# Deferring the second layer's weight load and hi/lo split past the opening phase of the two-layer group-norm/tanh kernel

A Trainium2 kernel in raw Bass, reviewed for correctness before it was run.

## The reference

~~~python
import numpy as np
import jax
import jax.numpy as jnp
def _softmax(x, axis=-1):
    return jax.nn.softmax(x, axis=axis)
def _gelu(x):
    return jax.nn.gelu(x, approximate=True)
def _silu(x):
    return jax.nn.silu(x)
def _sigmoid(x):
    return jax.nn.sigmoid(x)
def _layernorm(x, axis=-1, eps=1e-5):
    m = jnp.mean(x, axis=axis, keepdims=True)
    v = jnp.var(x, axis=axis, keepdims=True)
    return (x - m) / jnp.sqrt(v + eps)
def _scatter_add(tgt, idx, src, axis=0):
    return tgt.at[idx].add(src)
def _segment_sum(src, seg, n):
    return jax.ops.segment_sum(src, seg, n)
kernel_name = 'mk_conv_preact_d2_conv_nhwc512_5986df'
def setup_inputs(seed: int = 0):
    np.random.seed(seed)
    _w = jnp.asarray
    def _rec_inputs():
        import jax
        import jax.numpy as jnp
        _gk = jax.random.key(seed)
        x = -0.000125 + 0.9999 * jax.random.normal(jax.random.fold_in(_gk, 1), (8, 64, 128, 512), jnp.float32)
        return x
    x = _rec_inputs()
    def _L0_conv_setup():
        import jax, jax.numpy as jnp
        import numpy as np
        B, T1, T2, D, O = (8, 64, 128, 512, 512)
        key = jax.random.key(seed)
        k1, k2, k3 = jax.random.split(key, 3)
        X = jax.random.normal(k1, (B, T1, T2, D), dtype=jnp.float32)
        W = jax.random.normal(k2, (D, O), dtype=jnp.float32) * (1.0 / np.sqrt(D))
        b = jax.random.normal(k3, (O,), dtype=jnp.float32) * 0.01
        return {'X': X, 'W': W, 'b': b}
    _L0_conv_all = _L0_conv_setup()
    _L0_conv_in = {k: v for k, v in _L0_conv_all.items() if k in ('W', 'b', )}
    del _L0_conv_all
    def _L1_conv_setup():
        import jax, jax.numpy as jnp
        import numpy as np
        B, T1, T2, D, O = (8, 64, 128, 512, 512)
        key = jax.random.key(seed)
        k1, k2, k3 = jax.random.split(key, 3)
        X = jax.random.normal(k1, (B, T1, T2, D), dtype=jnp.float32)
        W = jax.random.normal(k2, (D, O), dtype=jnp.float32) * (1.0 / np.sqrt(D))
        b = jax.random.normal(k3, (O,), dtype=jnp.float32) * 0.01
        return {'X': X, 'W': W, 'b': b}
    _L1_conv_all = _L1_conv_setup()
    _L1_conv_in = {k: v for k, v in _L1_conv_all.items() if k in ('W', 'b', )}
    del _L1_conv_all
    return {
        "x": x,
        "L0_conv_W": _L0_conv_in["W"],
        "L0_conv_b": _L0_conv_in["b"],
        "L1_conv_W": _L1_conv_in["W"],
        "L1_conv_b": _L1_conv_in["b"],
    }
def reference(x, L0_conv_W, L0_conv_b, L1_conv_W, L1_conv_b):
    import jax
    import jax.numpy as jnp
    def _L0_conv_ref(X, W, b):
        import jax, jax.numpy as jnp
        import numpy as np
        B, T1, T2, D, O = (8, 64, 128, 512, 512)
        return jnp.tanh(jnp.einsum('btsd,do->btso', X, W) + b)
    def _L1_conv_ref(X, W, b):
        import jax, jax.numpy as jnp
        import numpy as np
        B, T1, T2, D, O = (8, 64, 128, 512, 512)
        return jnp.tanh(jnp.einsum('btsd,do->btso', X, W) + b)
    def _gn(v, G=32, eps=1e-5):
        B_, H_, W_, C_ = v.shape
        g = v.reshape(B_, H_, W_, G, C_ // G)
        m = jnp.mean(g, axis=(1, 2, 4), keepdims=True)
        s = jnp.var(g, axis=(1, 2, 4), keepdims=True)
        return ((g - m) / jnp.sqrt(s + eps)).reshape(v.shape)
    def _ln_c(v, eps=1e-6):
        m = jnp.mean(v, axis=-1, keepdims=True)
        s = jnp.var(v, axis=-1, keepdims=True)
        return (v - m) / jnp.sqrt(s + eps)
    def _ln_t(v, eps=1e-5):
        m = jnp.mean(v, axis=-1, keepdims=True)
        s = jnp.var(v, axis=-1, keepdims=True)
        return (v - m) / jnp.sqrt(s + eps)
    def _to_tokens(v):
        B_, H_, W_, C_ = v.shape
        return v.reshape(B_, H_ * W_, C_)
    def _from_tokens(t, like):
        return t.reshape(like.shape)
    x = x + _L0_conv_ref(_gn(x), L0_conv_W, L0_conv_b)
    x = x + _L1_conv_ref(_gn(x), L1_conv_W, L1_conv_b)
    return x
_drawn_inputs = setup_inputs
def setup_inputs(seed=0):
    import zlib
    import numpy as np
    out = dict(_drawn_inputs(seed))
    spreads = {}
    factors = {'L0_conv_b': 8.0, 'L1_conv_b': 8.0}
    for name, (base, spread) in spreads.items():
        noise = np.random.default_rng([zlib.crc32(name.encode()), seed]).standard_normal(out[name].shape)
        drawn = base * np.exp(spread * noise) if base else spread * noise
        out[name] = jnp.asarray(drawn.astype(out[name].dtype))
    for name, factor in factors.items():
        out[name] = (out[name] * factor).astype(out[name].dtype)
    return out
~~~

## The kernel before

This version passed the check below.

~~~python
from contextlib import ExitStack
import concourse.bass as bass
from concourse import mybir
F32 = mybir.dt.float32
F32R = mybir.dt.float32r
ALU = mybir.AluOpType
ACT = mybir.ActivationFunctionType
P = 128
IMAGES, HEIGHT, WIDTH, CHANNELS = 8, 64, 128, 512
GROUPS = 32
PER_GROUP = CHANNELS // GROUPS
EPS = 1e-5
LAYERS = 2
TOKENS = HEIGHT * WIDTH
KT = CHANNELS // P
CHUNK = 512
CHUNKS = TOKENS // CHUNK
UNITS = LAYERS * CHUNKS
LAST = CHUNKS - 1
STEPS = KT * KT
Q = 32
QUADS = P // Q
BLOCKS = CHUNK // Q
AT_EARLY = 4
AT_L1 = (8, 13, 17, 22)
AT_IN = (8, 13, 17, 22)
THREES = CHUNKS // 3
FIRST_TURNED = KT * (THREES + 1)
BN = 6
EARLY = CHUNKS - 2
BASE = 1
def preact_conv_stack(nc, x, w0, b0, w1, b1, out):
    def quads(a):
        return a.rearrange("n h w c -> n (h w) c").rearrange("n (j b i) (q d) -> n j q i b d", b=BLOCKS, i=Q, q=QUADS)
    x_quads, out_quads = quads(x), quads(out)
    x_tokens = x[0].rearrange("h w c -> (h w) c").rearrange("(j g p) c -> j p g c", g=KT, p=P)
    with ExitStack() as ctx:
        def sb(name, shape, dt=F32):
            return ctx.enter_context(nc.sbuf_tensor(name, shape, dt))
        def psum(name, shape):
            return ctx.enter_context(nc.psum_tensor(name, shape, F32))
        def sem(name):
            return ctx.enter_context(nc.semaphore(name))
        ring = sb("ring", [P, CHUNKS, KT, CHUNK])
        w_hi = sb("w_hi", [P, LAYERS, KT, CHANNELS], F32R)
        w_lo = sb("w_lo", [P, LAYERS, KT, CHANNELS], F32R)
        x_hi = sb("x_hi", [P, KT, CHUNK], F32R)
        x_lo = sb("x_lo", [P, KT, CHUNK], F32R)
        xn = sb("xn", [P, 2, CHUNK])
        th = sb("th", [P, KT, CHUNK])
        rows_in = sb("rows_in", [P, 2, BLOCKS, KT, Q])
        rows_out = sb("rows_out", [P, 2, BLOCKS, KT, Q])
        bias = sb("bias", [P, LAYERS, KT])
        group_mean = sb("group_mean", [P, P])
        stats = sb("stats", [P, KT, (CHUNKS + 1) * BN])
        early_agg = sb("early_agg", [P, KT, 2])
        minus_early = sb("minus_early", [P, KT])
        agg = sb("agg", [P, KT, 2])
        channel_var = sb("channel_var", [P, KT])
        moments = sb("moments", [P, KT, 2])
        minus_drift = sb("minus_drift", [P, KT])
        minus_mean = sb("minus_mean", [P, KT])
        var_eps = sb("var_eps", [P, KT])
        power = sb("power", [P, 1])
        rstd = sb("rstd", [P, KT])
        shift = sb("shift", [P, KT])
        scratch = rows_out[:, 0].rearrange("p b k i -> p (b k i)").rearrange("p (k c) -> p k c", k=KT)
        tile_rows = [a.rearrange("p (g c) -> p g c", g=KT)
                     for a in (rows_out[:, 1].rearrange("p b k i -> p (b k i)"),
                               ring[:, LAST].rearrange("p k t -> p (k t)"))]
        identity = xn[:, 0, 0:P]
        w_raw = [th[:, :, :], scratch]
        acc = [[psum(f"acc{h}{o}", [P, CHUNK]) for o in range(KT)] for h in range(2)]
        early_sums = acc[0][KT - 1]
        moment_sums = acc[1][0]
        filled = sem("filled")
        identity_ready = sem("identity_ready")
        consts = sem("consts")
        w_come = [sem(f"w_come{l}") for l in range(LAYERS)]
        bias_come = sem("bias_come")
        w_high = sem("w_high")
        w_split = sem("w_split")
        rows_come = [sem(f"rows_come{i}") for i in range(2)]
        stored = [sem(f"stored{i}") for i in range(2)]
        dve_rows_come = [sem(f"dve_rows_come{i}") for i in range(2)]
        pe_rows_come = [sem(f"pe_rows_come{i}") for i in range(4)]
        reordered = sem("reordered")
        transposed = sem("transposed")
        copied_in = sem("copied_in")
        turned_in = sem("turned_in")
        staged = sem("staged")
        turned_out = sem("turned_out")
        xn_ready = sem("xn_ready")
        hi_ready = sem("hi_ready")
        lo_ready = sem("lo_ready")
        steps_done = sem("steps_done")
        tanh_done = sem("tanh_done")
        added = sem("added")
        agg_ready = sem("agg_ready")
        parts_ready = sem("parts_ready")
        moments_ready = sem("moments_ready")
        moments_done = sem("moments_done")
        drift_kept = sem("drift_kept")
        var_ready = sem("var_ready")
        mean_ready = sem("mean_ready")
        early_ready = sem("early_ready")
        early_done = sem("early_done")
        early_kept = sem("early_kept")
        rstd_ready = sem("rstd_ready")
        shift_ready = sem("shift_ready")
        def used(u, k, by_output):
            return STEPS * u + ((KT - 1) * KT + k + 1 if by_output else KT * (k + 1))
        def summed(u, o, by_output):
            return STEPS * u + (KT * (o + 1) if by_output else (KT - 1) * KT + o + 1)
        def tanhs(u, o):
            return KT * (u + 1) + o + 1
        def loads(n, c):
            return CHUNKS // 2 * (n - 1) + c // 2 + 1 + (n if c % 2 == 0 else 0)
        def turns(n, c, k):
            return FIRST_TURNED + KT * (CHUNKS * (n - 1) + c) + k + 1
        def copies(m, k):
            return KT * (m + 2) + k + 1
        def pe_chunk(m):
            return 3 * (m // 2) + 1 + m % 2
        def w_parts(l, q):
            raw = w_raw[l].rearrange("p k (q o i) -> p q k o i", q=QUADS, i=Q)[:, q]
            hi, lo = (w[:, l].rearrange("p k (o q i) -> p q k o i", q=QUADS, i=Q)[:, q] for w in (w_hi, w_lo))
            return raw, hi, lo
        block = ctx.enter_context(nc.Block())
        @block.sync
        def _(sp):
            def load_half(n, c, half):
                for q in range(QUADS):
                    sp.dma_start(rows_in[Q * q:Q * q + Q, half].rearrange("i b k d -> i b (k d)"),
                                 x_quads[n, c, q]).then_inc(rows_come[half], 16)
            def load(n, c, half):
                sp.wait_ge(turned_in, turns(n, c - 2, KT - 1))
                load_half(n, c, half)
            def load_for_dve(j):
                if j > 1:
                    sp.wait_ge(turned_in, KT * (j - 1))
                for q in range(QUADS):
                    sp.dma_start(rows_in[Q * q:Q * q + Q, j % 2].rearrange("i b k d -> i b (k d)"),
                                 x_quads[0, 3 * j, q]).then_inc(dve_rows_come[j % 2], 16)
            def load_for_pe(m):
                if m > 3:
                    sp.wait_ge(reordered, KT * (m - 3))
                c = pe_chunk(m)
                sp.dma_start(ring[:, c], x_tokens[c]).then_inc(pe_rows_come[m % 4], 16)
            def load_w(l, w, b):
                w_quads = w.rearrange("(q k i) o -> q i k o", q=QUADS, i=Q)
                b_quads = b.rearrange("(q k i) -> q i k", q=QUADS, i=Q)
                for q in range(QUADS):
                    sp.dma_start(w_raw[l][Q * q:Q * q + Q], w_quads[q]).then_inc(w_come[l], 16)
                    with nc.allow_non_contiguous_dma(reason="one bias value per partition"):
                        sp.dma_start(bias[Q * q:Q * q + Q, l, :], b_quads[q]).then_inc(bias_come, 16)
            def store(n, c, half):
                sp.wait_ge(turned_out, BASE + KT * (CHUNKS * n + c + 1))
                for q in range(QUADS):
                    sp.dma_start(out_quads[n, c, q], rows_out[Q * q:Q * q + Q, half]
                                 .rearrange("i b k d -> i b (k d)")).then_inc(stored[half], 16)
            def load_last_early(n, first=False):
                sp.wait_ge(turned_in, FIRST_TURNED if first else turns(n - 1, LAST - 1, KT - 1))
                load_half(n, LAST, 0)
            def exchange(n, more=True):
                sp.wait_ge(staged, KT * (n + 1))
                load_half(n + 1, 0, 0)
                load(n + 1, 1, 1)
                with sp.Fori(0, CHUNKS // 2 - 1) as pair:
                    for h in range(2):
                        store(n, 2 * pair + h, h)
                        load(n + 1, 2 * pair + h + 2, h)
                store(n, LAST - 1, 0)
                if more:
                    load_last_early(n + 2)
                store(n, LAST, 1)
            for h in range(2):
                sp.sem_inc(stored[h], BASE)
            load_for_dve(0)
            for j in range(THREES):
                load_for_pe(2 * j)
                load_for_dve(j + 1)
                load_for_pe(2 * j + 1)
                if j == 1:
                    load_w(0, w0, b0)
                    load_w(1, w1, b1)
            load_last_early(1, first=True)
            with sp.Fori(0, IMAGES - 2) as n:
                exchange(n)
            exchange(IMAGES - 2, False)
            with sp.Fori(0, CHUNKS // 2) as pair:
                for h in range(2):
                    store(IMAGES - 1, 2 * pair + h, h)
            for h in range(2):
                sp.wait_ge(stored[h], BASE + 16 * QUADS * IMAGES * CHUNKS // 2)
        @block.gpsimd
        def _(pool):
            pool.memset(identity, 1.0).then_inc(filled, 1)
            pool.memset(group_mean[:, :], 1.0 / PER_GROUP).then_inc(filled, 1)
            pool.memset(power[:, :], -0.5).then_inc(consts, 1)
            pool.wait_ge(filled, 1)
            pool.affine_select(out=identity, in_=identity, compare_op=ALU.is_equal, fill=0.0, base=0,
                               pattern=[[-1, P]], channel_multiplier=1).then_inc(identity_ready, 1)
            pool.wait_ge(filled, 2)
            blocks = group_mean[:, :].rearrange("p (g i) -> p g i", i=PER_GROUP)
            pool.affine_select(out=blocks, in_=blocks, compare_op=ALU.is_ge, fill=0.0, base=0,
                               pattern=[[-PER_GROUP, P // PER_GROUP], [0, PER_GROUP]],
                               channel_multiplier=1).then_inc(filled, 1)
            pool.wait_ge(filled, 3)
            pool.affine_select(out=blocks, in_=blocks, compare_op=ALU.is_ge, fill=0.0, base=PER_GROUP - 1,
                               pattern=[[PER_GROUP, P // PER_GROUP], [0, PER_GROUP]],
                               channel_multiplier=-1).then_inc(consts, 1)
            pool.wait_ge(consts, 1)
            for l in range(LAYERS):
                for q in range(QUADS):
                    raw, hi, lo = w_parts(l, q)
                    pool.wait_ge(w_high, QUADS * l + q + 1)
                    pool.tensor_tensor(lo, raw, hi.bitcast(F32), ALU.subtract).then_inc(w_split, 1)
            def scale_and_shift(stage, k):
                pool.wait_ge(var_ready, KT * stage + k + 1)
                pool.tensor_tensor(rstd[:, k:k + 1], var_eps[:, k:k + 1], power[:, :], ALU.pow)\
                    .then_inc(rstd_ready, 1)
                pool.wait_ge(rstd_ready, KT * stage + k + 1)
                pool.wait_ge(mean_ready, KT * stage + k + 1)
                pool.tensor_tensor(shift[:, k:k + 1], minus_mean[:, k:k + 1], rstd[:, k:k + 1], ALU.mult)\
                    .then_inc(shift_ready, 1)
            def add(u, chunk, o):
                pool.wait_ge(tanh_done, tanhs(u, o))
                pool.tensor_tensor(th[:, o], ring[:, chunk, o], th[:, o], ALU.add).then_inc(added, 1)
            def image(n, more):
                for k in range(KT):
                    scale_and_shift(LAYERS * n + 1, k)
                u = UNITS * n + CHUNKS
                with pool.Fori(0, LAST) as c:
                    for o in range(KT):
                        add(u + c, c, o)
                for o in range(KT):
                    if more and o == KT - 1:
                        scale_and_shift(LAYERS * (n + 1), o)
                    add(u + LAST, LAST, o)
                    if more and o < KT - 1:
                        scale_and_shift(LAYERS * (n + 1), o)
            for k in range(KT):
                scale_and_shift(0, k)
            with pool.Fori(0, IMAGES - 1) as n:
                image(n, True)
            image(IMAGES - 1, False)
        @block.tensor
        def _(pe):
            def step(u, layer, by_output, h, s, first=False):
                o, k = divmod(s, KT) if by_output else (s % KT, s // KT)
                bank = acc[h][o][:, :]
                if o == 0:
                    pe.wait_ge(lo_ready, KT * u + k + 1)
                if k == 0 and not first:
                    pe.wait_ge(tanh_done, tanhs(u - 2, o))
                cols = slice(o * P, (o + 1) * P)
                pe.matmul(bank, w_lo[:, layer, k, cols], x_hi[:, k], start=(k == 0), stop=False)
                pe.matmul(bank, w_hi[:, layer, k, cols], x_lo[:, k], start=False, stop=False)
                pe.matmul(bank, w_hi[:, layer, k, cols], x_hi[:, k], start=False,
                          stop=(k == KT - 1)).then_inc(steps_done, 1)
            def early_means(stage, last=None):
                pe.wait_ge(early_ready, KT * stage + KT)
                if last is not None:
                    pe.wait_ge(tanh_done, tanhs(last - 1, KT - 1))
                pe.matmul(early_sums[:, 0:KT], group_mean[:, :], early_agg[:, :, 0], start=True, stop=True)\
                    .then_inc(early_done, 1)
            def group_moments(stage, k, last=None):
                pe.wait_ge(moments_ready, KT * stage + k + 1)
                if k:
                    pe.wait_ge(var_ready, KT * stage + k)
                elif last is not None:
                    pe.wait_ge(tanh_done, tanhs(last, 0))
                pe.matmul(moment_sums[:, 2 * k:2 * k + 2], group_mean[:, :], moments[:, k], start=True, stop=True)\
                    .then_inc(moments_done, 1)
            def unit(u, layer, by_output, h, between, first=False):
                for s in range(STEPS):
                    step(u, layer, by_output, h, s, first)
                    for what, *args in between.get(s, ()):
                        what(*args)
            def middle(n, layer):
                with pe.Fori(0, CHUNKS // 2 - 1) as pair:
                    for i in range(2):
                        j = 2 * pair + i + 1
                        unit(UNITS * n + CHUNKS * layer + j, layer, False, 1 - i, {})
            def layer0_first(n, first=False):
                stage = LAYERS * n
                if first:
                    between = {2: [(group_moments, 0, 2)], 6: [(group_moments, 0, 3)]}
                else:
                    between = {AT_IN[2] - STEPS: [(group_moments, stage, 2)], AT_IN[3] - STEPS: [(group_moments, stage, 3)]}
                unit(UNITS * n, 0, False, 0, between, first)
            def layer0_rest(n):
                middle(n, 0)
                stage = LAYERS * n + 1
                u = UNITS * n + LAST
                unit(u, 0, True, 1,
                     {AT_EARLY: [(early_means, stage, u)], AT_L1[0]: [(group_moments, stage, 0, u)],
                      AT_L1[1]: [(group_moments, stage, 1)]})
            def layer1(n, incoming):
                stage = LAYERS * n + 1
                unit(UNITS * n + CHUNKS, 1, False, 0,
                     {AT_L1[2] - STEPS: [(group_moments, stage, 2)], AT_L1[3] - STEPS: [(group_moments, stage, 3)]})
                middle(n, 1)
                u = UNITS * n + CHUNKS + LAST
                between = {}
                if incoming:
                    stage = LAYERS * (n + 1)
                    between = {AT_EARLY: [(early_means, stage, u)], AT_IN[0]: [(group_moments, stage, 0, u)],
                               AT_IN[1]: [(group_moments, stage, 1)]}
                unit(u, 1, True, 1, between)
            def transpose_chunk(m, i):
                pe.wait_ge(reordered, KT * (m + 1))
                for k in range(KT):
                    pe.wait_ge(copied_in, copies(m - 2, k))
                    for g in range(KT):
                        done = pe.transpose(acc[i][k][:, P * g:P * g + P], tile_rows[i][:, g, P * k:P * k + P],
                                            identity)
                    done.then_inc(transposed, 1)
            pe.wait_ge(identity_ready, 1)
            with pe.Fori(0, THREES) as j:
                for i in range(2):
                    transpose_chunk(2 * j + i, i)
            pe.wait_ge(copied_in, copies(2 * THREES - 1, KT - 1))
            pe.wait_ge(consts, 2)
            early_means(0)
            group_moments(0, 0)
            group_moments(0, 1)
            pe.wait_ge(w_split, LAYERS * QUADS)
            layer0_first(0, first=True)
            with pe.Fori(0, IMAGES - 1) as n:
                layer0_rest(n)
                layer1(n, True)
                layer0_first(n + 1)
            layer0_rest(IMAGES - 1)
            layer1(IMAGES - 1, False)
        @block.scalar
        def _(act):
            def normalize(u, chunk, k, first=False):
                if not first:
                    act.wait_ge(lo_ready, KT * u + k - 1)
                act.activation(xn[:, k % 2], ring[:, chunk, k], ACT.Identity, bias=shift[:, k:k + 1],
                               scale=rstd[:, k:k + 1]).then_inc(xn_ready, 1)
            def normalize_first(u, stage, k, first=False):
                act.wait_ge(shift_ready, KT * stage + k + 1)
                normalize(u, 0, k, first)
            def high(u, k, by_output, first=False):
                act.wait_ge(xn_ready, KT * u + k + 1)
                if not first:
                    act.wait_ge(steps_done, used(u - 1, k, by_output))
                act.activation(x_hi[:, k], xn[:, k % 2], ACT.Copy).then_inc(hi_ready, 1)
            def squash(u, n, layer, chunk, h, o, by_output, behind):
                act.wait_ge(steps_done, summed(u, o, by_output))
                if behind == 0:
                    act.wait_ge(added, KT * (u - 1) + o + 1)
                elif behind == 1:
                    act.wait_ge(turned_out, BASE + KT * (CHUNKS * n + chunk - 1) + o + 1)
                act.activation(th[:, o], acc[h][o][:, :], ACT.Tanh, bias=bias[:, layer, o:o + 1])\
                    .then_inc(tanh_done, 1)
            def prepare(u, chunk):
                normalize(u, chunk, 0)
                normalize(u, chunk, 1)
                high(u, 0, False)
                high(u, 1, False)
                normalize(u, chunk, 2)
                high(u, 2, False)
            def squash_all(u, n, layer, chunk, next_chunk, h, behind):
                for o in range(KT):
                    if o == 1:
                        normalize(u + 1, next_chunk, KT - 1)
                    if o == KT - 1:
                        high(u + 1, KT - 1, False)
                    squash(u, n, layer, chunk, h, o, False, behind)
            def middle(n, layer):
                with act.Fori(0, CHUNKS // 2 - 1) as pair:
                    for i in range(2):
                        c = 2 * pair + i + 1
                        u = UNITS * n + CHUNKS * layer + c
                        prepare(u + 1, c + 1)
                        squash_all(u, n, layer, c, c + 1, 1 - i, layer)
            def first_unit(u, n, layer, first=False):
                high(u, KT - 1, True, first)
                prepare(u + 1, 1)
                squash_all(u, n, layer, 0, 1, 0, None if first else 1 - layer)
            def layer0_rest(n):
                middle(n, 0)
                u, stage = UNITS * n + LAST, LAYERS * n + 1
                squash(u, n, 0, LAST, 1, 0, True, 0)
                squash(u, n, 0, LAST, 1, 1, True, 0)
                normalize_first(u + 1, stage, 0)
                squash(u, n, 0, LAST, 1, 2, True, 0)
                high(u + 1, 0, True)
                normalize_first(u + 1, stage, 1)
                squash(u, n, 0, LAST, 1, 3, True, 0)
                high(u + 1, 1, True)
                normalize_first(u + 1, stage, 2)
                high(u + 1, 2, True)
                normalize_first(u + 1, stage, 3)
            def layer1(n, incoming):
                first_unit(UNITS * n + CHUNKS, n, 1)
                middle(n, 1)
                u, stage = UNITS * n + CHUNKS + LAST, LAYERS * (n + 1)
                if not incoming:
                    for o in range(KT):
                        squash(u, n, 1, LAST, 1, o, True, 1)
                    return
                squash(u, n, 1, LAST, 1, 0, True, 1)
                squash(u, n, 1, LAST, 1, 1, True, 1)
                normalize_first(u + 1, stage, 0)
                high(u + 1, 0, True)
                squash(u, n, 1, LAST, 1, 2, True, 1)
                normalize_first(u + 1, stage, 1)
                high(u + 1, 1, True)
                normalize_first(u + 1, stage, 2)
                high(u + 1, 2, True)
                normalize_first(u + 1, stage, 3)
                squash(u, n, 1, LAST, 1, 3, True, 1)
            def reorder(m):
                act.wait_ge(pe_rows_come[m % 4], 16 * (m // 4 + 1))
                rows = ring[:, pe_chunk(m)]
                for g in range(KT):
                    act.activation(tile_rows[m % 2][:, g].rearrange("p (k q d) -> p k q d", k=KT, q=QUADS),
                                   rows[:, g].rearrange("p (q k d) -> p k q d", k=KT, q=QUADS),
                                   ACT.Copy).then_inc(reordered, 1)
            def copy_in(m):
                for k in range(KT):
                    act.wait_ge(transposed, KT * m + k + 1)
                    act.activation(ring[:, pe_chunk(m), k], acc[m % 2][k][:, :], ACT.Copy).then_inc(copied_in, 1)
            act.sem_inc(tanh_done, KT)
            act.sem_inc(copied_in, 2 * KT)
            reorder(0)
            for m in range(4):
                reorder(m + 1)
                copy_in(m)
            act.wait_ge(bias_come, 16 * LAYERS * QUADS)
            for l in range(LAYERS):
                act.wait_ge(w_come[l], 16 * QUADS)
                for q in range(QUADS):
                    raw, hi, _ = w_parts(l, q)
                    act.activation(hi, raw, ACT.Copy).then_inc(w_high, 1)
            for m in range(4, 2 * THREES):
                if m + 1 < 2 * THREES:
                    reorder(m + 1)
                copy_in(m)
            for k in range(KT):
                normalize_first(0, 0, k, first=(k < 2))
                if k < KT - 1:
                    high(0, k, True, first=True)
            first_unit(0, 0, 0, first=True)
            with act.Fori(0, IMAGES - 1) as n:
                layer0_rest(n)
                layer1(n, True)
                first_unit(UNITS * (n + 1), n + 1, 0)
            layer0_rest(IMAGES - 1)
            layer1(IMAGES - 1, False)
        @block.vector
        def _(dve):
            def low(u, k):
                dve.wait_ge(hi_ready, KT * u + k + 1)
                dve.tensor_tensor(x_lo[:, k], xn[:, k % 2], x_hi[:, k].bitcast(F32), ALU.subtract)\
                    .then_inc(lo_ready, 1)
            def add(u, chunk, o):
                dve.wait_ge(tanh_done, tanhs(u, o))
                dve.tensor_tensor(ring[:, chunk, o], ring[:, chunk, o], th[:, o], ALU.add).then_inc(added, 1)
            def turn_out(u, n, chunk, half, o):
                dve.wait_ge(added, KT * u + o + 1)
                if o == 0:
                    dve.wait_ge(stored[half], BASE + 8 * QUADS * (CHUNKS * n + chunk - half))
                dve.transpose(rows_out[:, half, :, o, :], th[:, o].rearrange("p (b i) -> p b i", i=Q))\
                    .then_inc(turned_out, 1)
            def stats_of_sum(u, chunk, o):
                dve.wait_ge(added, KT * u + o + 1)
                dve.bn_stats(stats[:, o, bass.ds(chunk * BN, BN)], ring[:, chunk, o])
            def turn_in(n, chunk, half, k):
                if k == 0:
                    dve.wait_ge(rows_come[half], 16 * QUADS * loads(n, chunk))
                dve.wait_ge(added, KT * (UNITS * (n - 1) + CHUNKS + chunk) + k + 1)
                dve.transpose(ring[:, chunk, k].rearrange("p (b i) -> p b i", i=Q), rows_in[:, half, :, k, :])\
                    .then_inc(turned_in, 1)
            def stats_of_input(n, chunk, k):
                dve.wait_ge(turned_in, turns(n, chunk, k))
                dve.bn_stats(stats[:, k, bass.ds((chunk + 1) * BN, BN)], ring[:, chunk, k])
            def first_turn_in(chunk):
                j = chunk // 3
                dve.wait_ge(dve_rows_come[j % 2], 16 * QUADS * (j // 2 + 1))
                if chunk == LAST:
                    dve.wait_ge(transposed, KT * 2 * THREES)
                dve.transpose(ring[:, chunk].rearrange("p k (b i) -> p k b i", i=Q),
                              rows_in[:, j % 2].rearrange("p b k i -> p k b i")).then_inc(turned_in, KT)
            def first_stats(chunk, k):
                j, i = divmod(chunk, 3)
                if i:
                    dve.wait_ge(copied_in, copies(2 * j + i - 1, k))
                else:
                    dve.wait_ge(turned_in, KT * j + k + 1)
                dve.bn_stats(stats[:, k, (chunk + 1) * BN:(chunk + 2) * BN], ring[:, chunk, k])
            def stage_last(n):
                dve.wait_ge(rows_come[0], 16 * QUADS * (loads(n, 0) - 1))
                dve.wait_ge(stored[0], BASE + 8 * QUADS * CHUNKS * (n - 1))
                for k in range(KT):
                    dve.transpose(scratch[:, k].rearrange("p (b i) -> p b i", i=Q), rows_in[:, 0, :, k, :])\
                        .then_inc(staged, 1)
                for k in range(KT):
                    dve.wait_ge(staged, KT * (n - 1) + k + 1)
                    dve.bn_stats(stats[:, k, CHUNKS * BN:(CHUNKS + 1) * BN], scratch[:, k])
            def aggregate_early(base):
                dve.drain()
                for k in range(KT):
                    dve.bn_aggr(early_agg[:, k], stats[:, k, base * BN:(base + EARLY) * BN]).then_inc(early_ready, 1)
            def keep_early(stage):
                dve.wait_ge(early_done, stage + 1)
                dve.tensor_scalar(minus_early[:, :], early_sums[:, 0:KT], -1.0, None, ALU.mult)\
                    .then_inc(early_kept, 1)
            def channel_moments(stage, k, base):
                dve.drain()
                dve.bn_aggr(agg[:, k], stats[:, k, base * BN:(base + CHUNKS) * BN]).then_inc(agg_ready, 1)
                if k == 0:
                    dve.wait_ge(early_kept, stage + 1)
                dve.wait_ge(agg_ready, KT * stage + k + 1)
                dve.tensor_tensor(moments[:, k, 0:1], agg[:, k, 0:1], minus_early[:, k:k + 1], ALU.add)\
                    .then_inc(parts_ready, 1)
                dve.tensor_scalar(channel_var[:, k:k + 1], agg[:, k, 1:2], EPS, None, ALU.add)\
                    .then_inc(parts_ready, 1)
                dve.wait_ge(parts_ready, 2 * (KT * stage + k + 1))
                dve.scalar_tensor_tensor(moments[:, k, 1:2], moments[:, k, 0:1], moments[:, k, 0:1],
                                         channel_var[:, k:k + 1], ALU.mult, ALU.add).then_inc(moments_ready, 1)
            def group_variance(stage, k):
                dve.wait_ge(moments_done, KT * stage + k + 1)
                dve.tensor_scalar(minus_drift[:, k:k + 1], moment_sums[:, 2 * k:2 * k + 1], -1.0, None, ALU.mult)\
                    .then_inc(drift_kept, 1)
                dve.wait_ge(drift_kept, KT * stage + k + 1)
                dve.scalar_tensor_tensor(var_eps[:, k:k + 1], minus_drift[:, k:k + 1], moment_sums[:, 2 * k:2 * k + 1],
                                         moment_sums[:, 2 * k + 1:2 * k + 2], ALU.mult, ALU.add).then_inc(var_ready, 1)
                dve.tensor_tensor(minus_mean[:, k:k + 1], minus_drift[:, k:k + 1], minus_early[:, k:k + 1], ALU.add)\
                    .then_inc(mean_ready, 1)
            def first_unit(u, n, layer, first=False):
                low(u, KT - 1)
                if layer == 0 and not first:
                    for o in range(KT):
                        turn_out(u - 1, n - 1, LAST, 1, o)
                        turn_in(n, LAST, 1, o)
                        if o:
                            low(u + 1, o - 1)
                else:
                    for k in range(KT - 1):
                        low(u + 1, k)
            def layer0_middle(n, begin, end):
                with dve.Fori(begin, end) as pair:
                    for i in range(2):
                        c = 2 * pair + i + 1
                        u = UNITS * n + c
                        add(u - 1, c - 1, 0)
                        add(u - 1, c - 1, 1)
                        low(u, KT - 1)
                        add(u - 1, c - 1, 2)
                        add(u - 1, c - 1, 3)
                        stats_of_sum(u - 1, c - 1, 0)
                        stats_of_sum(u - 1, c - 1, 1)
                        low(u + 1, 0)
                        stats_of_sum(u - 1, c - 1, 2)
                        stats_of_sum(u - 1, c - 1, 3)
                        low(u + 1, 1)
                        low(u + 1, 2)
            def layer0_rest(n, incoming):
                half = (CHUNKS // 2 - 1) // 2
                layer0_middle(n, 0, half)
                if incoming:
                    stage_last(n + 1)
                layer0_middle(n, half, CHUNKS // 2 - 1)
                u, stage = UNITS * n + LAST, LAYERS * n + 1
                aggregate_early(0)
                add(u - 1, LAST - 1, 0)
                stats_of_sum(u - 1, LAST - 1, 0)
                add(u - 1, LAST - 1, 1)
                low(u, KT - 1)
                add(u - 1, LAST - 1, 2)
                add(u - 1, LAST - 1, 3)
                keep_early(stage)
                add(u, LAST, 0)
                stats_of_sum(u, LAST, 0)
                channel_moments(stage, 0, 0)
                stats_of_sum(u - 1, LAST - 1, 1)
                group_variance(stage, 0)
                add(u, LAST, 1)
                stats_of_sum(u, LAST, 1)
                channel_moments(stage, 1, 0)
                stats_of_sum(u - 1, LAST - 1, 2)
                group_variance(stage, 1)
                low(u + 1, 0)
                add(u, LAST, 2)
                stats_of_sum(u, LAST, 2)
                channel_moments(stage, 2, 0)
                low(u + 1, 1)
                group_variance(stage, 2)
                add(u, LAST, 3)
                stats_of_sum(u - 1, LAST - 1, 3)
                stats_of_sum(u, LAST, 3)
                channel_moments(stage, 3, 0)
                low(u + 1, 2)
                group_variance(stage, 3)
            def layer1(n, incoming):
                first_unit(UNITS * n + CHUNKS, n, 1)
                for c in range(1, LAST):
                    u, h = UNITS * n + CHUNKS + c, (c - 1) % 2
                    turn_out(u - 1, n, c - 1, h, 0)
                    low(u, KT - 1)
                    if incoming:
                        turn_in(n + 1, c - 1, h, 0)
                    turn_out(u - 1, n, c - 1, h, 1)
                    if incoming:
                        turn_in(n + 1, c - 1, h, 1)
                        stats_of_input(n + 1, c - 1, 0)
                    low(u + 1, 0)
                    turn_out(u - 1, n, c - 1, h, 2)
                    if incoming:
                        turn_in(n + 1, c - 1, h, 2)
                        stats_of_input(n + 1, c - 1, 1)
                    low(u + 1, 1)
                    turn_out(u - 1, n, c - 1, h, 3)
                    if incoming:
                        turn_in(n + 1, c - 1, h, 3)
                        stats_of_input(n + 1, c - 1, 2)
                    low(u + 1, 2)
                    if incoming:
                        stats_of_input(n + 1, c - 1, 3)
                u, stage = UNITS * n + CHUNKS + LAST, LAYERS * (n + 1)
                if not incoming:
                    turn_out(u - 1, n, LAST - 1, 0, 0)
                    low(u, KT - 1)
                    for o in range(1, KT):
                        turn_out(u - 1, n, LAST - 1, 0, o)
                    for o in range(KT):
                        turn_out(u, n, LAST, 1, o)
                    return
                low(u, KT - 1)
                aggregate_early(1)
                turn_out(u - 1, n, LAST - 1, 0, 0)
                keep_early(stage)
                for k in range(KT):
                    if k == 1:
                        turn_out(u - 1, n, LAST - 1, 0, 1)
                        group_variance(stage, 0)
                    elif k == 2:
                        turn_out(u - 1, n, LAST - 1, 0, 2)
                        group_variance(stage, 1)
                        low(u + 1, 0)
                    elif k == 3:
                        low(u + 1, 1)
                        group_variance(stage, 2)
                    turn_in(n + 1, LAST - 1, 0, k)
                    stats_of_input(n + 1, LAST - 1, k)
                    channel_moments(stage, k, 1)
                low(u + 1, 2)
                group_variance(stage, 3)
                turn_out(u - 1, n, LAST - 1, 0, 3)
            dve.sem_inc(turned_out, BASE)
            for c in (0, 3, 1, 2, 6, 4, 5, 9, 7, 8, 12, 10, 11, 13):
                if c % 3 == 0:
                    first_turn_in(c)
                for k in range(KT):
                    first_stats(c, k)
            aggregate_early(1)
            first_turn_in(LAST)
            for k in range(KT):
                if k == 0:
                    keep_early(0)
                first_stats(LAST - 1, k)
                if k:
                    group_variance(0, k - 1)
                first_stats(LAST, k)
                channel_moments(0, k, 1)
                if k:
                    low(0, k - 1)
            group_variance(0, KT - 1)
            dve.wait_ge(w_split, LAYERS * QUADS)
            first_unit(0, 0, 0, first=True)
            with dve.Fori(0, IMAGES - 1) as n:
                layer0_rest(n, True)
                layer1(n, True)
                first_unit(UNITS * (n + 1), n + 1, 0)
            layer0_rest(IMAGES - 1, False)
            layer1(IMAGES - 1, False)
def kernel(**inputs):
    import numpy as _np
    import concourse.bacc as _bacc
    from concourse import mybir as _mybir
    from concourse.bass_utils import run_bass_kernel_spmd as _run
    nc = _bacc.Bacc("TRN2", target_bir_lowering=False, num_devices=1, dynamic_dma_scratch_size=1024)
    arrays, args = {}, []
    for name in ("x", "L0_conv_W", "L0_conv_b", "L1_conv_W", "L1_conv_b"):
        a = _np.ascontiguousarray(inputs[name])
        arrays[f"in_{name}"] = a
        args.append(nc.dram_tensor(f"in_{name}", a.shape, _mybir.dt.from_np(a.dtype), kind="ExternalInput").ap())
    shape = (IMAGES, HEIGHT, WIDTH, CHANNELS)
    args.append(nc.dram_tensor("out", shape, _mybir.dt.float32, kind="ExternalOutput").ap())
    preact_conv_stack(nc, *args)
    result = _run(nc, [arrays], core_ids=[0])
    return result.results[0]["out"]
~~~

## The change

The opening phase should no longer wait for both layers' weights before the first matmul. Layer 0's weights are still fetched early and split into a rounded part and a remainder while the input is being turned. Layer 1's weights are fetched after all opening input loads, rounded by ScalarE between its first normalizations, and completed by GpSimd after the first scales and shifts. TensorE therefore starts on layer 0 after four split parts, and VectorE takes the wait for all eight just before the image loop.

~~~diff
--- before.py
+++ after.py
@@ -182,9 +182,9 @@
                 load_for_dve(j + 1)
                 load_for_pe(2 * j + 1)
                 if j == 1:
                     load_w(0, w0, b0)
-                    load_w(1, w1, b1)
+            load_w(1, w1, b1)
             load_last_early(1, first=True)
             with sp.Fori(0, IMAGES - 2) as n:
                 exchange(n)
             exchange(IMAGES - 2, False)
@@ -210,9 +210,9 @@
             pool.affine_select(out=blocks, in_=blocks, compare_op=ALU.is_ge, fill=0.0, base=PER_GROUP - 1,
                                pattern=[[PER_GROUP, P // PER_GROUP], [0, PER_GROUP]],
                                channel_multiplier=-1).then_inc(consts, 1)
             pool.wait_ge(consts, 1)
-            for l in range(LAYERS):
+            def split_w(l):
                 for q in range(QUADS):
                     raw, hi, lo = w_parts(l, q)
                     pool.wait_ge(w_high, QUADS * l + q + 1)
                     pool.tensor_tensor(lo, raw, hi.bitcast(F32), ALU.subtract).then_inc(w_split, 1)
@@ -239,10 +239,12 @@
                         scale_and_shift(LAYERS * (n + 1), o)
                     add(u + LAST, LAST, o)
                     if more and o < KT - 1:
                         scale_and_shift(LAYERS * (n + 1), o)
+            split_w(0)
             for k in range(KT):
                 scale_and_shift(0, k)
+            split_w(1)
             with pool.Fori(0, IMAGES - 1) as n:
                 image(n, True)
             image(IMAGES - 1, False)
         @block.tensor
@@ -325,9 +327,9 @@
             pe.wait_ge(consts, 2)
             early_means(0)
             group_moments(0, 0)
             group_moments(0, 1)
-            pe.wait_ge(w_split, LAYERS * QUADS)
+            pe.wait_ge(w_split, QUADS)
             layer0_first(0, first=True)
             with pe.Fori(0, IMAGES - 1) as n:
                 layer0_rest(n)
                 layer1(n, True)
@@ -425,28 +427,31 @@
             def copy_in(m):
                 for k in range(KT):
                     act.wait_ge(transposed, KT * m + k + 1)
                     act.activation(ring[:, pe_chunk(m), k], acc[m % 2][k][:, :], ACT.Copy).then_inc(copied_in, 1)
+            def round_w(l, q):
+                raw, hi, _ = w_parts(l, q)
+                act.activation(hi, raw, ACT.Copy).then_inc(w_high, 1)
             act.sem_inc(tanh_done, KT)
             act.sem_inc(copied_in, 2 * KT)
             reorder(0)
             for m in range(4):
                 reorder(m + 1)
                 copy_in(m)
-            act.wait_ge(bias_come, 16 * LAYERS * QUADS)
-            for l in range(LAYERS):
-                act.wait_ge(w_come[l], 16 * QUADS)
-                for q in range(QUADS):
-                    raw, hi, _ = w_parts(l, q)
-                    act.activation(hi, raw, ACT.Copy).then_inc(w_high, 1)
+            act.wait_ge(w_come[0], 16 * QUADS)
+            for q in range(QUADS):
+                round_w(0, q)
             for m in range(4, 2 * THREES):
                 if m + 1 < 2 * THREES:
                     reorder(m + 1)
                 copy_in(m)
+            act.wait_ge(bias_come, 16 * LAYERS * QUADS)
+            act.wait_ge(w_come[1], 16 * QUADS)
             for k in range(KT):
                 normalize_first(0, 0, k, first=(k < 2))
                 if k < KT - 1:
                     high(0, k, True, first=True)
+                round_w(1, k)
             first_unit(0, 0, 0, first=True)
             with act.Fori(0, IMAGES - 1) as n:
                 layer0_rest(n)
                 layer1(n, True)
@@ -671,10 +676,10 @@
                 channel_moments(0, k, 1)
                 if k:
                     low(0, k - 1)
             group_variance(0, KT - 1)
+            first_unit(0, 0, 0, first=True)
             dve.wait_ge(w_split, LAYERS * QUADS)
-            first_unit(0, 0, 0, first=True)
             with dve.Fori(0, IMAGES - 1) as n:
                 layer0_rest(n, True)
                 layer1(n, True)
                 first_unit(UNITS * (n + 1), n + 1, 0)
~~~

## The check

The check is the build for the chip, then a run in the instruction-level simulator with its race detector on. The run must end, and the outputs must be finite and agree with the reference within bounds. The ways it can end:

A. it passes
B. a data race: two accesses to the same memory (SBUF, PSUM or DRAM) that nothing orders, a PSUM bank conflict among them
C. a semaphore race: a wait that different increments can meet, or an increment or clear that is not ordered with a wait and can change what the wait sees
D. deadlock or hang: instructions wait on each other for ever, whether the build finds the cycle, the simulator stops, or the run times out
E. NaN or inf turns up in an output or on the way
F. wrong values: finite, but they differ from the reference by more than the check allows
G. a read of memory that was never written or still holds another tile's data, or an access out of bounds
H. the build refuses the kernel: no space, an operand or instruction that the hardware rules do not allow, or a check of the builder such as low-precision accumulation
I. the chip stops the program with an error

## The review, before the run

**Layer 1 weights against their reader.** This is the place that deserves the least trust. TensorE now waits only `pe.wait_ge(w_split, QUADS)`, yet it later reads `w_hi[:, 1]` and `w_lo[:, 1]` with no wait of its own.
- The first such read is unit u = 16, whose step s = 0 waits `lo_ready` ≥ 4·16+1 = 65. The 65th increment is `low(16, 0)`, issued in `layer0_rest(0)`.
- VectorE reaches that only after `dve.wait_ge(w_split, LAYERS * QUADS)`. Only `low(0, 3)` and `low(1, 0..2)` precede that wait, which brings `lo_ready` to 7.
- The chain is therefore ScalarE `w_high` 8, GpSimd `w_split` 8, VectorE, `lo_ready` 65, TensorE. The old kernel already relied on chains of this kind.

**Layer 0 weights.** GpSimd runs `split_w(0)` before `split_w(1)`, so value 4 of `w_split` can only mean layer 0 is complete. Each split waits its own `w_high` value, so the rounded half is ordered as well. Concurrent layer 1 writes touch another slice of `w_hi` and `w_lo`.

**`th` as the layer 0 staging buffer.** Its next writer is `squash` at u = 0, which waits `steps_done`. TensorE produces that only after `w_split` ≥ 4, when GpSimd has finished reading `th`. Safe.

**`scratch` = `rows_out[:, 0]` as the layer 1 staging buffer.** `tile_rows[0]` is half 1 and `tile_rows[1]` is `ring[:, LAST]`, so the opening transposes never touch it. The later writers are `stage_last(1)` and `turn_out` into half 0, both on VectorE after `w_split` ≥ 8. By then the DMA, ScalarE's rounding and GpSimd's subtraction are all done. Safe.

**VectorE's early `first_unit`.** It runs only `low`, which touches `xn`, `x_hi` and `x_lo`, and none of the weights or `scratch`. Reuse of `x_lo` is still guarded by `hi_ready`, behind ScalarE's `steps_done` wait.

**PSUM.** `early_sums` is `acc[0][3]`. Unit 0 overwrites it only after `lo_ready` ≥ 1, and `low(0, 0)` follows `keep_early(0)`. `moment_sums` is `acc[1][0]`. Unit 1 overwrites it after `lo_ready` ≥ 5, and `low(1, 0)` follows `group_variance(0, 3)`. Between moment matmuls the `var_ready` wait still holds. The weaker TensorE wait exposes neither bank.

**Counts.**
- `bias_come` gets 2·4·16 = 128 and is awaited at 128 before any `squash`.
- Each `w_come` gets 64 and is awaited at 64.
- `round_w(1, k)` runs for k = 0..3. KT = QUADS = 4, so all four parts are covered and `w_high` ends at 8.

**Deadlock, opening loads.** SP reaches `load_w(1, ...)` after `load_for_dve(5)` (`turned_in` ≥ 16, chunks 0, 3, 6, 9) and `load_for_pe(9)` (`reordered` ≥ 24). Neither needs layer 1 weights. ScalarE asks for `w_come[1]` only after its last `copy_in`.

**Deadlock, first normalization.**
- GpSimd finishes `split_w(0)` from `w_high` 4, then its four scales and shifts, and only then waits for `w_high` 5..8.
- `shift_ready` 3 needs `group_moments(0, 2)`, which TensorE runs after step 2 of unit 0. That needs `lo_ready` 1 and `w_split` 4.
- `group_moments(0, 3)`, after step 6, needs `lo_ready` 2 and `var_ready` 3, both available.
- ScalarE then issues `round_w(1, 3)` before `first_unit`, so `w_split` reaches 8. No cycle remains.

**Semaphore order.** All `w_split` increments come from GpSimd and all `w_high` increments from ScalarE, each in program order. Every wait on them is a monotone threshold.

**Build and numerics.** Operands, dtypes and allocation are unchanged. A wait directly ahead of a `Fori` already occurs with `identity_ready` on TensorE. The arithmetic is the same work in another order, and `xn` still alternates under the same `lo_ready` waits.

Chances: A 93%, B 3%, C 1%, D 1%, E 0.3%, F 0.7%, G 0.5%, H 0.4%, I 0.1%.

Forecast: A

## The result

The version passed the check.

## Which parts matter

Each of these was run through the same check:

- the change without its part at lines 329 to 329 (from `pe.wait_ge(w_split, LAYERS * QUADS)`) of the kernel before: deadlocked ("DeadlockException: Deadlock detected! / simulate(): machine quiescent with 10 timeline(s) still parked — deadlock: /   core 0 I-2425: parked on SemWait { wait: SyncWait { sync_type: semaphore, id: 141, ant_name: Some("shift_ready"), wait_mode: sem_ge_imm, wait_value: Some(3), wait_reg: None }, receive_overhead_ns: 4 }")
- the change without its part at lines 445 to 445 (from `for k in range(KT):`) of the kernel before: failed with a data race ("RaceCondition: Single-core race (core 0) / READ(rows_out) without proper synchronization with prior op WRITE(rows_out) that updates w_come1 to 16, but this READ only waited on w_come1 >= 0. The prior op is SDMA packets on HWDGE queue of SP (qSPDynamicHW) engines 0,1,2,3,4,5,6,7,8,9,10,11,12,13,14,15 (#42 on engine 0). / Prior Instruction I-106 :  SP DMACopy out=[dt.float32@rows_out_set:[[4096, 32], [512, 4], [1, 512]]] in=[dt.float32@in_L1_conv_W_set:[[512, 32], [16384, 4], [1, 512]]] queue=qSPDynamicHW mode=Copy oob_is_err=True cce_op=AluOpType.bypass s")

## Why

It holds because each read of layer 1's weights or of their staging buffer is still behind a wait, and no wait needs something issued after it on an engine in the same chain. Two runs with a part left out decide two of the places below. The rest follows from the code and the pass.

**TensorE's wait and the opening chain.** The change interleaves layer 1's rounding with the first normalizations. In code order:
- ScalarE has the `shift_ready` wait of `normalize_first(0, 0, k, ...)` ahead of `round_w(1, k)`.
- GpSimd has all four `scale_and_shift(0, k)` ahead of `split_w(1)`.
- TensorE has its `w_split` wait ahead of `layer0_first`, which contains `group_moments` for k = 2 and k = 3.

`shift_ready` 3 comes from GpSimd's third scale and shift, which waits `var_ready` 3. That comes from VectorE's `group_variance(0, 2)`, which waits `moments_done` 3. TensorE supplies it after step 2 of unit 0. So TensorE may require only what is complete before `scale_and_shift(0, 2)`, namely `w_split` 4.

With the old threshold of 8, ScalarE stops at `shift_ready` 3 with `w_high` at 6. GpSimd stops in `scale_and_shift(0, 2)` with `w_split` at 4, VectorE at `moments_done` 3, and TensorE at `w_split` 8. The run without this part deadlocked, and the wait it prints is `shift_ready` with value 3. Only ScalarE waits on that semaphore. The run reports ten parked timelines; the other holders are read from the code.

**Layer 1 staging in `rows_out[:, 0]`.** By line count, the part at line 445 is the insertion of `act.wait_ge(bias_come, 16 * LAYERS * QUADS)` and `act.wait_ge(w_come[1], 16 * QUADS)` ahead of the normalization loop. Without it the run failed with a race: a read of `rows_out` that "only waited on w_come1 >= 0" against the DMA from `in_L1_conv_W`. The message as printed does not name the reader; by the code the first read of that buffer is ScalarE's `round_w(1, 0)`. The threshold is 64 because four DMAs add 16 each, so all four have landed. The run stopped at this race, so it does not show separately what the bias wait prevents; `squash` reads `bias`.

**Layer 1 weights at their matmuls.** TensorE no longer waits for `w_split` 8. Unit 16 starts at `lo_ready` 65, and `low(16, 0)` follows VectorE's `dve.wait_ge(w_split, LAYERS * QUADS)` in program order. `lo_ready` is only 7 when VectorE reaches that wait. The same wait keeps `stage_last` and the first `turn_out` off `scratch` until ScalarE and GpSimd have finished reading it. By reading, dropping it would leave `stage_last(1)` unordered with GpSimd's reads in `split_w(1)`. TensorE's layer 1 reads and the first `turn_out` would still follow `split_w(1)` through GpSimd's program order, by `shift_ready` 5 and `added` 65. Not run.

**Which layer `w_split` 4 means.** GpSimd alone increments it, with `split_w(0)` first. Calling `split_w(1)` first would leave GpSimd waiting for `w_high` 5, which needs ScalarE's first layer 1 rounding, behind `shift_ready` 1, which GpSimd has not yet produced. Not run.

**Layer 0 staging in `th`.** The first `squash` waits for `steps_done`, and TensorE makes no step before `w_split` 4, when both readers of `th` are finished. Not tested alone.

**Not settled.** No run shows that SP's later `load_w(1, w1, b1)`, or VectorE's `first_unit` ahead of its wait, is needed for correctness. By the code, VectorE's wait in its old place would not close a cycle, since `group_moments(0, 3)` needs no `lo_ready` above 2, and VectorE issues its other needs, `moments_ready` 4 and `var_ready` 3, ahead of that place too; not run. No timing is shown.

## On a chip

No run on a chip and no timing is shown, so whether the shorter opening saves time there is open. The PSUM page of the Trainium skill says that accesses by two engines to one bank and quadrant at once raise an error on the chip; the code orders `early_sums` and `moment_sums` by semaphores, and the check counts a PSUM bank conflict as a data race, but nothing shown says whether it judges by bank and quadrant.

## The review in hindsight

The forecast was right. The deciding step was the walk through the first normalization: `shift_ready` 3 needs `group_moments(0, 2)`, which TensorE issues inside unit 0 and which therefore may require only `w_split` 4. The run with the old threshold deadlocked on exactly that wait.

There is one real weakness. ScalarE's moved `act.wait_ge(w_come[1], 16 * QUADS)` was handled as a step of the deadlock walk and as a count, "Each `w_come` gets 64 and is awaited at 64." The review did not name it as an order between the DMA into `rows_out[:, 0]` and `round_w(1, q)`; the `scratch` paragraph covered the opening transposes and the later writers. The run without it and the `bias_come` wait raced there.

The place given the least trust, TensorE's layer 1 reads behind `lo_ready`, was closed by correct numbers, but no run above tests it. The sentence "Only `low(0, 3)` and `low(1, 0..2)` precede that wait" omits `low(0, 0..2)`, which the total of 7 does include.

## What to carry to other kernels

When work is moved later and interleaved with another chain, go through every wait on its completion count and ask whether the engine holding that wait must first supply something the moved work now stands behind. Here the old threshold of 8 on TensorE deadlocked. Move the wait for the load along with the work that reads it: without the `bias_come` and `w_come[1]` waits ahead of the moved rounding, the read raced with the DMA. When one semaphore counts several stages, check, for a lowered threshold, that every increment of the stage waited for must come before any increment of a later stage.
